# Graph attention over 100000 edges followed by a per-node MLP

A Trainium2 kernel in raw Bass, and a series of changes to it. Each change is traced through the code, then its result is given.

The kernel projects 6250 normalised node rows in 49 tiles of 128, gathers and sums attention messages over the edges into the table `t["agg"]`, and then runs `finish`. `finish` walks the nodes in 13 chunks, twelve of four tiles and one of a single tile, with two slots for `x`, `agg`, `y`, `res` and `picks`. The sync engine loads and stores, the vector engine runs `front`, `choose` and `tail`, gpsimd adds `res`, the tensor engine runs the transposes, two layers over six `layer` buffers and a third into `y3`, and the scalar engine applies the Relu steps and square roots. The compute steps raise counting semaphores in `d`, the loads and stores raise `s_in` and `s_out`, and each consumer waits for the count that its chunk number implies.

## The inputs

The reference program's inputs, by name, type and shape:

~~~text
x: float32 [6250, 512]
src: int32 [100000]
dst: int32 [100000]
edge_attr_8: float32 [100000, 8]
L0_gnn_W: float32 [512, 512]
L0_gnn_b: float32 [512]
L0_gnn_w_att_src: float32 [8, 64]
L0_gnn_w_att_dst: float32 [8, 64]
L0_ffn_Wa: float32 [3, 160, 160]
L0_ffn_ba: float32 [3, 160]
L0_ffn_Ws: float32 [3, 160, 160]
L0_ffn_bs: float32 [3, 160]
~~~

## The kernel

This version passes the check below. Parts that the changes do not touch are left out, as marked.

~~~python
from contextlib import ExitStack
import concourse.bass as bass
import numpy as np
from concourse import mybir
F32 = mybir.dt.float32
I32 = mybir.dt.int32
BF16 = mybir.dt.bfloat16
ALU = mybir.AluOpType
ACT = mybir.ActivationFunctionType
AX = mybir.AxisListType.X
P = 128
N, D, HEADS, E = 6250, 512, 8, 100000
HD = D // HEADS
SLOPE = 0.2
EPS = 1e-5
NODE_TILES = -(-N // P)
NODES = NODE_TILES * P
ROWS = NODES + P
NOWHERE = NODES
DC = D // P
ROW = D + HEADS
GROUP = 7
GROUPS = -(-E // (P * GROUP))
EDGE_TILES = GROUPS * GROUP
TINY = 1e-30
FAR = 1 << 20
LOWEST = -3e38
SAFE_WIDTH = 64.0
RMAX = bass.bass_isa.ReduceOp.max
GE = 160
REM = GE - P
RESULT, CARRY_OUT = 100, 101
NIB_A, NIB_B, OP_ADD_IN, OP_SUB_IN = 0, 1, 35, 36
X_OP_ADD, X_OP_SUB = 105, 106
OPS_AT = 16
PAIRS = OPS_AT + 18
COMBOS = [(0, 0), (0, 1), (1, 0), (1, 1)]
OUTS = 6
CHUNK = 4
CHUNKS = NODE_TILES // CHUNK
# ... lines 41 to 48 left out
def reused(turn, slots=2):
    return not (isinstance(turn, int) and turn < slots)
def dma_count(turn, slot, slots=2):
    if isinstance(turn, int):
        return 16 * ((turn - slot) // slots + 1)
    return (turn - slot) * (16 // slots) + 16
def wait_alone(eng, semaphore, value, went_on):
    eng.wait_ge(semaphore, value)
    eng.sem_inc(went_on, 1)
# ... lines 58 to 61 left out
def split3(eng_wait, d, whole, hi, mid, lo, rest):
    nc_vector, wait = eng_wait
    nc_vector.tensor_copy(hi, whole).then_inc(d["hi"], 1)
    wait(d["hi"], 1)
    nc_vector.tensor_tensor(rest, whole, hi, ALU.subtract).then_inc(d["rest"], 1)
    wait(d["rest"], 1)
    nc_vector.tensor_copy(mid, rest).then_inc(d["mid"], 1)
    wait(d["mid"], 1)
    nc_vector.tensor_tensor(rest, rest, mid, ALU.subtract).then_inc(d["rest"], 1)
    wait(d["rest"], 2)
    nc_vector.tensor_copy(lo, rest).then_inc(d["lo"], 1)
def project(nc, top, banks, t, keep):
    with ExitStack() as ctx:
        def sb(name, shape, dt=F32):
            return ctx.enter_context(nc.sbuf_tensor(name, shape, dt))
        def sem(name):
            return top.enter_context(nc.semaphore(name))
# ... lines 79 to 117 left out
        CONSTS = 6 * 16
        last = NODE_TILES - 1
        with nc.Block() as block:
            @block.sync
            def _(sp):
                def store(n, s):
                    sp.wait_ge(s_esrc, n + 1)
                    sp.dma_start(t["h"][bass.ds(n * P, P), :], hrow[:, s, :]).then_inc(s_out[s], 16)
                def load(n, s):
                    if reused(n):
                        sp.wait_ge(s_xn, n - 1)
                    sp.dma_start(xt[:, s, :], t["x"][bass.ds(n * P, P), :]).then_inc(s_x[s], 16)
                load(0, 0)
                load(1, 1)
                sp.dma_start(keep["ident"][:, :], t["ident"]).then_inc(s_const, 16)
                sp.dma_start(wt[:, :, :], t["wt"].rearrange("(c p) n -> p c n", p=P)).then_inc(s_const, 16)
                sp.dma_start(bias3[:, :], t["bias3"]).then_inc(s_const, 16)
                sp.dma_start(pick3[:, :], t["pick3"]).then_inc(s_const, 16)
                sp.dma_start(w_src[:, :], t["w_src"]).then_inc(s_const, 16)
                sp.dma_start(w_dst[:, :], t["w_dst"]).then_inc(s_const, 16)
                for name in ("src", "dst", "dist"):
                    sp.dma_start(keep[name][:, :, :], t[name]).then_inc(s_edges, 16)
                sp.wait_ge(s_zero, 1)
                for table in (t["h"], t["agg"]):
                    sp.dma_start(table[NODES:ROWS, :], zeros[:, :]).then_inc(s_ztab, 16)
                for n, s in turns(sp, NODE_TILES):
                    if reused(n):
                        load(n, s)
                    if reused(n, 3):
                        store(n - 3, 1 - s)
                    sp.dma_start(t["agg"][bass.ds(n * P, P), :], zeros[:, :]).then_inc(s_ztab, 16)
                store(last - 2, 0)
                store(last - 1, 1)
                store(last, 0)
                sp.wait_ge(s_out[0], dma_count(last, 0))
                sp.wait_ge(s_out[1], dma_count(last - 1, 1))
                sp.wait_ge(s_ztab, 16 * (NODE_TILES + 2))
                sp.wait_ge(s_edges, 3 * 16)
            @block.gpsimd
            def _(pool):
                nc.gpsimd.memset(zeros[:, :], 0.0).then_inc(s_zero, 1)
                nc.gpsimd.memset(ones3[:, :], 1.0).then_inc(s_set, 1)
                pool.wait_ge(s_const, CONSTS)
                for n, s in turns(pool, NODE_TILES):
                    pool.wait_ge(s_row, n + 1)
                    if reused(n):
                        pool.wait_ge(s_edst, n - 1)
                    nc.gpsimd.tensor_tensor(prod_dst[:, s, :], hrow[:, s, 0:D], w_dst[:, :],
                                            ALU.mult).then_inc(s_pdst, 1)
            @block.vector
            def _(dve):
                def normalise(n, s):
# ... lines 170 to 182 left out
                    nc.vector.tensor_scalar(xn[:, s, :], xt[:, s, :], mean_var[:, s, 0:1], rstd[:, s, :],
                                            ALU.subtract, ALU.mult).then_inc(s_xn, 1)
                def scores(n, s):
                    dve.wait_ge(s_leak, n + 1)
# ... lines 187 to 197 left out
                    nc.vector.tensor_reduce(hrow[:, s, D:ROW], prod_src[:, :].rearrange("p (h d) -> p h d", h=HEADS),
                                            AX, ALU.add).then_inc(s_esrc, 1)
                    dve.wait_ge(s_pdst, n + 1)
                    nc.vector.tensor_reduce(keep["edst"][:, bass.ds(n * HEADS, HEADS)],
                                            prod_dst[:, s, :].rearrange("p (h d) -> p h d", h=HEADS), AX,
                                            ALU.add).then_inc(s_edst, 1)
                dve.wait_ge(s_const, CONSTS)
                split3((nc.vector, dve.wait_ge), parts, bias3[:, :], bias_part[0][:, :], bias_part[1][:, :],
# ... lines 206 to 209 left out
                for i in (1, 2):
                    dve.wait_ge(s_bias, i)
                    nc.vector.scalar_tensor_tensor(bias_sum[i][:, :], bias_part[i][:, :], pick3[:, i:i + 1],
                                                   bias_sum[i - 1][:, :], ALU.mult, ALU.add).then_inc(s_bias, 1)
                for n, s in turns(dve, NODE_TILES):
                    normalise(n, s)
# ... lines 216 to 220 left out
            def _(pe):
                def gemm(n, s):
                    pe.wait_ge(s_xnT, n + 1)
                    if reused(n):
                        pe.wait_ge(s_row, n - 1)
                    nc.tensor.matmul(ps_h[s][:, :], ones3[:, :], bias_sum[2][:, :], start=True, stop=False)
                    for c in range(DC):
                        mm = nc.tensor.matmul(ps_h[s][:, :], xnT[:, s, c * P:(c + 1) * P], wt[:, c, :],
                                              start=False, stop=(c == DC - 1))
                    mm.then_inc(s_h, 1)
                def transpose(n, s):
                    pe.wait_ge(s_xn, n + 1)
                    if reused(n):
                        pe.wait_ge(s_xnT, n - 1)
                    for c in range(DC):
                        tr = nc.tensor.transpose(ps_t[s][:, c * P:(c + 1) * P], xn[:, s, c * P:(c + 1) * P],
                                                 keep["ident"][:, :])
                    tr.then_inc(s_tr, 1)
                pe.wait_ge(s_const, CONSTS)
                pe.wait_ge(s_set, 1)
                pe.wait_ge(s_bias, 3)
                for n, s in turns(pe, NODE_TILES):
                    transpose(n, s)
                    if reused(n, 1):
                        gemm(n - 1, 1 - s)
                gemm(last, 0)
            @block.scalar
            def _(act):
                def leaky(n, s):
                    act.wait_ge(s_h, n + 1)
                    if reused(n):
                        act.wait_ge(s_row, n - 1)
                    nc.scalar.activation(leak[:, s, :], ps_h[s][:, :], ACT.Copy, scale=SLOPE).then_inc(s_leak, 1)
                def sqrt(n, s):
                    act.wait_ge(s_ve, n + 1)
                    if reused(n):
                        act.wait_ge(s_rstd, n - 1)
                    nc.scalar.activation(std[:, s, :], var_eps[:, s, :], ACT.Sqrt).then_inc(s_std, 1)
                def keep_src(n, s):
                    act.wait_ge(s_esrc, n + 1)
                    nc.scalar.activation(keep["esrc"][:, bass.ds(n * HEADS, HEADS)], hrow[:, s, D:ROW], ACT.Copy
                                         ).then_inc(s_kept, 1)
                sqrt(0, 0)
                for n, s in turns(act, NODE_TILES):
                    act.wait_ge(s_tr, n + 1)
                    if reused(n):
                        act.wait_ge(s_h, n - 1)
                    nc.scalar.activation(xnT[:, s, :], ps_t[s][:, :], ACT.Copy).then_inc(s_xnT, 1)
                    if not (isinstance(n, int) and n == last):
                        sqrt(n + 1, 1 - s)
                    if reused(n):
                        keep_src(n - 2, s)
                    if reused(n, 1):
                        leaky(n - 1, 1 - s)
                leaky(last, 0)
                keep_src(last - 1, 1)
                keep_src(last, 0)
def attend_any(nc, top, banks, t, keep, branch_semaphores):
    with ExitStack() as ctx:
        def sb(name, shape, dt=F32):
            return ctx.enter_context(nc.sbuf_tensor(name, shape, dt))
        def sem(name):
            branch_semaphores.append(top.enter_context(nc.semaphore(name)))
# ... lines 284 to 325 left out
        with nc.Block() as block:
            @block.sync
            def _(sp):
                sp.dma_start(before[:, :], t["before"]).then_inc(s_load, 16)
            @block.gpsimd
            def _(pool):
                def gather(out, table, idx, semaphore):
                    pool.indirect_dma_start(out=out[:, :], out_offset=None, in_=table[:, :],
                                            in_offset=bass.IndirectOffsetOnAxis(ap=idx[:, :], axis=0)
                                            ).then_inc(semaphore, 16)
                def scatter(table, row, semaphore):
                    pool.indirect_dma_start(out=table[:, :],
                                            out_offset=bass.IndirectOffsetOnAxis(ap=put_idx[:, :], axis=0),
                                            in_=row[:, :], in_offset=None, bounds_check=ROWS - 1,
                                            oob_is_err=False).then_inc(semaphore, 16)
                for n in edge_turns(pool):
                    wait_alone(pool, s_src, n + 1, s_pool_on)
                    gather(grow, t["h"], src_idx, s_g)
                    wait_alone(pool, s_dst, n + 1, s_pool_on)
                    gather(arow, t["agg"], dst_idx, s_a)
                    gather(mrow, t["maxima"], dst_idx, s_m)
                    pool.wait_ge(s_put, n + 1)
                    wait_alone(pool, done["anew"], 2 * (n + 1), s_pool_on)
                    scatter(t["agg"], anew, s_ap)
                    scatter(t["maxima"], mnew, s_mp)
                    pool.wait_ge(s_ap, 16 * (n + 1))
                    pool.wait_ge(s_mp, 16 * (n + 1))
            @block.vector
            def _(dve):
                dve.wait_ge(s_load, 16)
                def heads(ap):
                    return ap.rearrange("p (h d) -> p h d", h=HEADS)
                for n in edge_turns(dve):
# ... lines 359 to 361 left out
                    if reused(n, 1):
                        dve.wait_ge(s_mp, 16 * n)
                        dve.wait_ge(s_ap, 16 * n)
                    nc.vector.tensor_copy(src_idx[:, :], src[:, bass.ds(n, 1)]).then_inc(s_src, 1)
                    nc.vector.tensor_copy(dst_idx[:, :], dst[:, bass.ds(n, 1)]).then_inc(s_dst, 1)
                    nc.vector.tensor_copy(dcol[:, :], dst[:, bass.ds(n, 1)]).then_inc(s_dc, 1)
                    dve.wait_ge(s_dc, n + 1)
                    nc.vector.tensor_copy(dst_wide[:, :], dcol[:, 0:1].to_broadcast([P, P])
# ... lines 370 to 406 left out
                    nc.vector.tensor_tensor(diffs[:, 0:HEADS], mrow[:, 0:HEADS], mnew[:, 0:HEADS],
                                            ALU.subtract).then_inc(done["diffs"], 1)
                    nc.vector.tensor_tensor(diffs[:, HEADS:2 * HEADS], e[:, :], mnew[:, 0:HEADS],
                                            ALU.subtract).then_inc(done["diffs"], 1)
                    dve.wait_ge(done["exps"], n + 1)
                    step("coef", nc.vector.tensor_tensor(
# ... lines 413 to 430 left out
            def _(act):
                for n in edge_turns(act):
                    act.wait_ge(done["diffs"], 2 * (n + 1))
                    nc.scalar.activation(exps[:, :], diffs[:, :], ACT.Exp).then_inc(done["exps"], 1)
            @block.tensor
            def _(pe):
                for n in edge_turns(pe):
                    pe.wait_ge(done["dst_wide"], n + 1)
                    nc.tensor.transpose(wide_t[:, 0:P], dst_wide[:, :], keep["ident"][:, :]
                                        ).then_inc(done["dstT"], 1)
                    pe.wait_ge(done["e_wide"], n + 1)
                    for h in range(HEADS):
                        k = h % (HEADS // 2)
                        last = nc.tensor.transpose(e_t[h // (HEADS // 2)][:, k * P:(k + 1) * P], e_wide[:, h, :],
                                                   keep["ident"][:, :])
                    last.then_inc(done["eT"], 1)
                    pe.wait_ge(done["msg"], n + 1)
                    nc.tensor.matmul(sums[:, :], same[:, :], msg[:, :], start=True, stop=True)
                    nc.tensor.matmul(weights[:, 0:HEADS], same[:, :], exps[:, HEADS:2 * HEADS], start=True,
                                     stop=True).then_inc(done["sums"], 1)
def prepare(nc, top, banks, t, keep):
    with ExitStack() as ctx:
        def sb(name, shape, dt=F32):
            return ctx.enter_context(nc.sbuf_tensor(name, shape, dt))
        def sem(name):
            return top.enter_context(nc.semaphore(name))
# ... lines 457 to 479 left out
        with nc.Block() as block:
            @block.sync
            def _(sp):
                sp.wait_ge(d["ed_copies"], 2)
                sp.wait_ge(d["zero_rows"], 3)
                sp.dma_start(t["maxima"].rearrange("(n p) c -> p n c", p=P), maxima[:, :, :]).then_inc(s_tab, 16)
                sp.wait_ge(parts["lo"], 1)
                sp.dma_start(t["shifts"].rearrange("(n p) c -> p n c", p=P),
                             shifts3[:, :, :, :].rearrange("p n q c -> p n (q c)")).then_inc(s_tab, 16)
                sp.wait_ge(s_tab, 32)
            @block.gpsimd
            def _(pool):
                pool.wait_ge(d["base"], 1)
                nc.gpsimd.partition_broadcast(keep["bases"][:, :], base_row[:, :]).then_inc(s_bases, 1)
                pool.wait_ge(d["rel_max"], 1)
                pool.wait_ge(d["esrc_max"], 1)
                pool.wait_ge(d["negated"], 2)
                nc.gpsimd.partition_all_reduce(reach[:, :], spread[:, :], P, RMAX).then_inc(s_all, 1)
            @block.vector
            def _(dve):
# ... lines 500 to 526 left out
                nc.vector.tensor_tensor(steps[:, :], keep["bases"][:, 1:], keep["bases"][:, 0:GROUPS - 1],
                                        ALU.subtract).then_inc(d["steps"], 1)
                dve.wait_ge(s_all, 1)
                dve.wait_ge(d["steps"], 1)
# ... lines 531 to 552 left out
def attend_windows(nc, top, banks, t, keep, branch_semaphores):
    with ExitStack() as ctx:
        def sb(name, shape, dt=F32):
            return ctx.enter_context(nc.sbuf_tensor(name, shape, dt))
        def sem(name):
            return branch_semaphores.pop() if branch_semaphores else top.enter_context(nc.semaphore(name))
# ... lines 559 to 593 left out
        def filled(g, slot, per):
            return (g - slot) * (per // S3) + per
# ... lines 596 to 607 left out
        def old(g):
            return reused(g, S3)
        with nc.Block() as block:
            @block.sync
            def _(sp):
                sp.dma_start(node_no[:, :], t["node_no"]).then_inc(s_no, 16)
                def load_window(g, s):
                    base = sp.value_load(keep["bases_int"][0:1, bass.ds(g, 1)], min_val=0, max_val=NODES)
                    if old(g):
                        sp.wait_ge(d["edge_dst"], g - 2)
                    sp.dma_start(window[:, s, :], t["shifts"][bass.ds(base, P), :]).then_inc(s_win[s], 48)
                def store(g, s):
                    base = sp.value_load(keep["bases_int"][0:1, bass.ds(g, 1)], min_val=0, max_val=NODES)
                    if isinstance(g, int) and g == 0:
                        sp.wait_ge(d["evac"], 1)
                        sp.wait_ge(d["evac_w"], 1)
                    else:
                        sp.wait_ge(d["carried"], g)
                    sp.dma_start(t["agg"][bass.ds(base, P), :], summed[:, s, :]).then_inc(s_put[s], 48)
                def load_carry(g, s):
                    if isinstance(g, int) and g == 0:
                        return
                    base = sp.value_load(keep["bases_int"][0:1, bass.ds(g, 1)], min_val=0, max_val=NODES)
                    if reused(g):
                        sp.wait_ge(d["carried"], g - 1)
                    before = (s - 1) % S3
                    sp.wait_ge(s_put[before], filled(g - 1, before, 48))
                    sp.dma_start(carry[:, :], t["agg"][bass.ds(base, 1), :]).then_inc(s_carry, 16)
                for u, slot in rounds(sp, 4):
                    stage(u, slot, 0, load_window)
                    stage(u, slot, 4, load_carry)
                    stage(u, slot, 4, store)
                for g in range(GROUPS - S3, GROUPS):
                    sp.wait_ge(s_put[g % S3], filled(g, g % S3, 48))
            @block.gpsimd
            def _(pool):
                for g, s in rounds(pool, 0):
                    wait_alone(pool, s_idx, g + 1, s_pool_on)
                    if old(g):
                        wait_alone(pool, d["msg"], g - 2, s_pool_on)
                    for j in range(GROUP):
                        pool.indirect_dma_start(
                            out=gathered[:, s, j, :], out_offset=None, in_=t["h"][:, :],
                            in_offset=bass.IndirectOffsetOnAxis(ap=src_idx[:, s, j:j + 1], axis=0)
                        ).then_inc(s_g[s], 48)
            @block.vector
            def _(dve):
# ... lines 655 to 661 left out
                def scores(g, s):
                    dve.wait_ge(s_g[s], filled(g, s, 48 * GROUP))
                    dve.wait_ge(d["edge_dst"], g + 1)
                    nc.vector.tensor_reduce(
                        at_dst[:, :, :], edge_dst[:, 0:GROUP * 6 * HEADS]
                        .rearrange("p (j q c) -> p j c q", j=GROUP, q=3), AX, ALU.add).then_inc(d["at_dst"], 1)
                    dve.wait_ge(d["at_dst"], g + 1)
                    nc.vector.tensor_tensor(score[:, :, :], gathered[:, s, :, D:ROW], at_dst[:, :, 0:HEADS],
                                            ALU.add).then_inc(d["score"], 1)
                    dve.wait_ge(d["score"], g + 1)
                    nc.vector.scalar_tensor_tensor(leaky[:, :, :], score[:, :, :], SLOPE, score[:, :, :], ALU.mult,
# ... lines 673 to 735 left out
                def transpose(g, s):
                    pe.wait_ge(d["member16"], g + 1)
                    if not (isinstance(g, int) and g == 0):
                        pe.wait_ge(d["memberT"], g)
                    for j in range(GROUP):
                        last = nc.tensor.transpose(member_t[:, j * P:(j + 1) * P], member16[:, s, j, :],
                                                   ident16[:, :])
                    last.then_inc(d["member_t"], 1)
# ... lines 744 to 771 left out
                def copy(out, in_):
                    return nc.scalar.activation(out, in_, ACT.Copy)
# ... lines 774 to 813 left out
def finish(nc, top, banks, t, keep):
    with ExitStack() as ctx:
        def sb(name, shape, dt=F32):
            return ctx.enter_context(nc.sbuf_tensor(name, shape, dt))
        def sem(name):
            return top.enter_context(nc.semaphore(name))
        C = CHUNK
# ... lines 821 to 875 left out
        per_chunk = ("wsum rsum x1 var_eps std rstd res best first ops_hi ops_rest ops_mid ops_rest2 ops_lo "
                     "feats_nibbles flags both m_add all "
                     "m_sub active active2 feats_t featsT mm h1 h2 y3 v3 added subbed value clipped shifted "
                     "rounded carry carried").split()
        per_tile = "scaled stats mean_var y hits hot placed".split()
        d = {k: sem("fin_" + k) for k in per_chunk + per_tile}
        def chunks(eng):
            for c in range(4):
                yield c, c % 2, C
            with eng.Fori(2, CHUNKS // 2) as i:
                yield 2 * i, 0, C
                yield 2 * i + 1, 1, C
            yield CHUNKS, 0, NODE_TILES - CHUNKS * C
        LAST = NODE_TILES - CHUNKS * C
        def is_last(c):
            return isinstance(c, int) and c == CHUNKS
        with nc.Block() as block:
            @block.sync
            def _(sp):
                for name, tile in (("w1", w1), ("w1_pick", w1_pick), ("w2", w2), ("w3", w3), ("b2", b2), ("b3", b3),
                                   ("countdown", countdown), ("digits", digits)):
                    whole = tile[:, :, :] if len(tile.shape) == 3 else tile[:, :]
                    sp.dma_start(whole, t[name]).then_inc(s_w, 16)
                def load(c, s, k):
                    if reused(c):
                        wait_alone(sp, d["res"], c - 1, s_sp_on)
                    rows = bass.ds(c * (C * P), k * P)
                    sp.dma_start(x[:, s, 0:k, :], t["x"][rows, :].rearrange("(k p) n -> p k n", p=P)
                                 ).then_inc(s_in[s], 16)
                    sp.dma_start(agg[:, s, 0:k, :], t["agg"][rows, :].rearrange("(k p) n -> p k n", p=P)
                                 ).then_inc(s_in[s], 16)
                def store(c, s, k):
                    wait_alone(sp, d["placed"], c * C + k, s_sp_on)
                    wait_alone(sp, d["carried"], c + 1, s_sp_on)
                    if k == C:
                        sp.dma_start(t["out"][bass.ds(c * (C * P), C * P), :].rearrange("(k p) n -> p k n", p=P),
                                     res[:, s, :, :]).then_inc(s_out[s], 16)
                    else:
                        rows = N - CHUNKS * C * P
                        sp.dma_start(t["out"][N - rows:N, :], res[0:rows, s, 0, :]).then_inc(s_out[s], 16)
                for c, s, k in chunks(sp):
                    load(c, s, k)
                    if reused(c, 3):
                        store(c - 3, 1 - s, C)
                store(CHUNKS - 2, 0, C)
                store(CHUNKS - 1, 1, C)
                store(CHUNKS, 0, NODE_TILES - CHUNKS * C)
                sp.wait_ge(s_out[0], dma_count(CHUNKS, 0))
                sp.wait_ge(s_out[1], dma_count(CHUNKS - 1, 1))
            @block.gpsimd
            def _(pool):
                for c, s, k in chunks(pool):
                    pool.wait_ge(d["y"], c * C + k)
                    if reused(c):
                        pool.wait_ge(s_out[s], dma_count(c - 2, s))
                    nc.gpsimd.tensor_tensor(res[:, s, 0:k, :], x[:, s, 0:k, :], y[:, s, 0:k, :], ALU.add
                                            ).then_inc(d["res"], 1)
            @block.scalar
            def _(act):
                def sqrt(c, k):
                    act.wait_ge(d["var_eps"], c + 1)
                    nc.scalar.activation(std[:, 0:k], var_eps[:, 0:k], ACT.Sqrt).then_inc(d["std"], 1)
                def features(c, k):
                    w = k * P
                    act.wait_ge(d["feats_t"], c + 1)
                    if reused(c, 1):
                        act.wait_ge(d["mm"], 10 * (c - 1) + 5)
                    nc.scalar.activation(featsT[:, 0:w], feats_t[0:PAIRS, 0:w], ACT.Copy).then_inc(d["featsT"], 1)
                def relu1(c, k):
                    w = k * P
                    for g in range(5):
                        act.wait_ge(d["mm"], 10 * c + g + 1)
                        nc.scalar.activation(h1[:, g, 0:w], layer[g][:, 0:w], ACT.Relu).then_inc(d["h1"], 1)
                def relu2(c, k, groups):
                    w = k * P
                    for g in groups:
                        act.wait_ge(d["mm"], 10 * c + 5 + g + 1)
                        if reused(c, 1):
                            act.wait_ge(d["y3"], c)
                        nc.scalar.activation(h2[:, g, 0:w], layer[(5 + g) % 6][:, 0:w], ACT.Relu,
                                             bias=b2[:, g:g + 1]).then_inc(d["h2"], 1)
                act.wait_ge(s_w, 8 * 16)
                nc.scalar.activation(ident16[:, :], keep["ident"][:, :], ACT.Copy).then_inc(s_i16, 1)
                sqrt(0, C)
                features(0, C)
                for c, s, k in chunks(act):
                    relu1(c, k)
                    if not is_last(c):
                        if isinstance(c, int) and c == CHUNKS - 1:
                            sqrt(c + 1, LAST)
                        else:
                            sqrt(c + 1, C)
                    relu2(c, k, (0, 1, 2))
                    if not is_last(c):
                        features(c + 1, LAST if isinstance(c, int) and c == CHUNKS - 1 else C)
                    relu2(c, k, (3, 4))
            @block.tensor
            def _(pe):
                def transpose(c, s, k):
                    for name in ("ops_hi", "ops_mid", "ops_lo"):
                        pe.wait_ge(d[name], c + 1)
                    if reused(c, 1):
                        pe.wait_ge(d["featsT"], c)
                    wait_alone(pe, d["feats_nibbles"], c + 1, s_pe_on)
                    for j in range(k):
                        last = nc.tensor.transpose(feats_t[0:PAIRS, j * P:(j + 1) * P], feats[:, s, j, :],
                                                   ident16[:, :])
                    last.then_inc(d["feats_t"], 1)
                def layer1(c, k):
                    w = k * P
                    pe.wait_ge(d["featsT"], c + 1)
                    for g in range(5):
                        if reused(c, 1):
                            pe.wait_ge(d["h2"], 5 * (c - 1) + min(g + 2, 5))
                        nc.tensor.matmul(layer[g][:, 0:w], w1_sum[2][:, g, :], featsT[:, 0:w], start=True,
                                         stop=True).then_inc(d["mm"], 1)
                def layer2(c, k, groups):
                    w = k * P
                    for g in groups:
                        bank = layer[(5 + g) % 6]
                        if g < 4:
                            pairs = ((g, g), (4 + g, 4))
                        else:
                            pairs = tuple((8 + i, i) for i in range(5))
                        for i, (weights, units) in enumerate(pairs):
                            last = nc.tensor.matmul(bank[:, 0:w], w2[:, weights, :], h1[:, units, 0:w],
                                                    start=(i == 0), stop=(i == len(pairs) - 1))
                        last.then_inc(d["mm"], 1)
                def layer3(c, k):
                    pe.wait_ge(d["h2"], 5 * (c + 1))
                    if reused(c, 1):
                        pe.wait_ge(d["v3"], c)
                    for j in range(k):
                        for g in range(5):
                            last = nc.tensor.matmul(y3[:, 8 * j:8 * j + 8], h2[:, g, j * P:(j + 1) * P],
                                                    w3[:, g, :], start=(g == 0), stop=(g == 4))
                    last.then_inc(d["y3"], 1)
                pe.wait_ge(s_w, 8 * 16)
                pe.wait_ge(s_ones, 2)
                pe.wait_ge(s_i16, 1)
                pe.wait_ge(s_w1, 3)
                transpose(0, 0, C)
                for c, s, k in chunks(pe):
                    layer1(c, k)
                    if reused(c, 1):
                        layer3(c - 1, C)
                    pe.wait_ge(d["h1"], 5 * (c + 1))
                    layer2(c, k, (0, 1, 2))
                    if not is_last(c):
                        transpose(c + 1, 1 - s, LAST if isinstance(c, int) and c == CHUNKS - 1 else C)
                    layer2(c, k, (3, 4))
                layer3(CHUNKS, LAST)
            @block.vector
            def _(dve):
                def front(c, s, k):
                    def need(name):
                        dve.wait_ge(d[name], c + 1)
                    def need_tiles(name):
                        dve.wait_ge(d[name], c * C + k)
                    loaded = 2 * dma_count(c, s) if isinstance(c, int) else (c - s) * 16 + 32
                    dve.wait_ge(s_in[s], loaded)
                    xk, ak = x[:, s, 0:k, :], agg[:, s, 0:k, :]
                    nc.vector.tensor_scalar_max(wsum[:, 0:k, :], ak[:, :, D:ROW], TINY).then_inc(d["wsum"], 1)
                    need("wsum")
                    nc.vector.reciprocal(rsum[:, 0:k, :], wsum[:, 0:k, :]).then_inc(d["rsum"], 1)
                    need("rsum")
# ... lines 1042 to 1045 left out
                    need_tiles("scaled")
                    nc.vector.tensor_tensor(xk, xk, ak[:, :, 0:D], ALU.add).then_inc(d["x1"], 1)
                    need("x1")
                    for j in range(k):
# ... lines 1050 to 1060 left out
                    for j in range(k):
                        nc.vector.tensor_scalar(y[:, s, j, :], x[:, s, j, :], mean_var[:, j, 0:1], rstd[:, j:j + 1],
                                                ALU.subtract, ALU.mult).then_inc(d["y"], 1)
                    need_tiles("y")
                    if reused(c):
# ... lines 1066 to 1068 left out
                    def spread(in_):
                        return in_.unsqueeze(2).to_broadcast([P, k, 3, 2])
                    codes = y[:, s, 0:k, X_OP_ADD:X_OP_SUB + 1]
                    nc.vector.tensor_copy(ops(0), spread(codes)).then_inc(d["ops_hi"], 1)
                    need("ops_hi")
                    nc.vector.tensor_tensor(ops_rest[:, 0:k, :], codes, ops(0)[:, :, 0, :], ALU.subtract
                                            ).then_inc(d["ops_rest"], 1)
                    need("ops_rest")
                    nc.vector.tensor_copy(ops(1), spread(ops_rest[:, 0:k, :])).then_inc(d["ops_mid"], 1)
                    need("ops_mid")
                    nc.vector.tensor_tensor(ops_rest[:, 0:k, :], ops_rest[:, 0:k, :], ops(1)[:, :, 0, :],
                                            ALU.subtract).then_inc(d["ops_rest2"], 1)
                    need("ops_rest2")
                    nc.vector.tensor_copy(ops(2), spread(ops_rest[:, 0:k, :])).then_inc(d["ops_lo"], 1)
                    for j in range(k):
                        nc.vector.scalar_tensor_tensor(hits[:, j, :], y[:, s, j, 16:80], 0.5, countdown[:, :],
                                                       ALU.is_gt, ALU.mult).then_inc(d["hits"], 1)
                    nc.vector.tensor_scalar(flags[:, 0:k, :], y[:, s, 0:k, 0:3], 0.5, None, ALU.is_gt
                                            ).then_inc(d["flags"], 1)
                    need_tiles("hits")
                    nc.vector.tensor_reduce(best[:, 0:k, :], hits[:, 0:k, :].rearrange("p k (f j) -> p k f j", j=16),
                                            AX, ALU.max).then_inc(d["best"], 1)
                    need("best")
                    nc.vector.tensor_scalar(first[:, 0:k, :], best[:, 0:k, :], -1.0, 16.0, ALU.mult, ALU.add
                                            ).then_inc(d["first"], 1)
                    need("first")
                    for j in range(k):
                        ins = nc.vector.scalar_tensor_tensor(
                            feats[:, s, j, 0:12].rearrange("p (w f) -> p w f", w=3),
                            best[:, j, :].unsqueeze(1).to_broadcast([P, 3, 4]), 0.0,
                            first[:, j, :].unsqueeze(1).to_broadcast([P, 3, 4]), ALU.is_gt, ALU.mult)
                    ins.then_inc(d["feats_nibbles"], 1)
                def choose(c, s, k):
                    def need(name):
                        dve.wait_ge(d[name], c + 1)
                    need("flags")
                    mark, add, sub = (flags[:, 0:k, i] for i in range(3))
                    nc.vector.tensor_tensor(picks[:, s, 0:k, 0], mark, add, ALU.mult).then_inc(d["m_add"], 1)
                    nc.vector.tensor_tensor(both[:, s, 0:k, 0], mark, sub, ALU.mult).then_inc(d["both"], 1)
                    need("both")
                    nc.vector.tensor_tensor(both[:, s, 0:k, 1], both[:, s, 0:k, 0], add, ALU.mult
                                            ).then_inc(d["all"], 1)
                    need("all")
                    nc.vector.tensor_tensor(picks[:, s, 0:k, 1], both[:, s, 0:k, 0], both[:, s, 0:k, 1],
                                            ALU.subtract).then_inc(d["m_sub"], 1)
                    need("m_sub")
                    need("m_add")
                    nc.vector.tensor_tensor(active[:, s, 0:k], picks[:, s, 0:k, 0], picks[:, s, 0:k, 1], ALU.add
                                            ).then_inc(d["active"], 1)
                    need("active")
                    nc.vector.tensor_scalar_mul(active2[:, s, 0:k], active[:, s, 0:k], 2.0).then_inc(d["active2"], 1)
                def tail(c, s, k):
                    def need(name):
                        dve.wait_ge(d[name], c + 1)
                    need("y3")
                    nc.vector.tensor_tensor(v3[:, 0:k, :], y3[:, 0:8 * k].rearrange("p (k o) -> p k o", o=8),
                                            b3[:, :].unsqueeze(1).to_broadcast([P, k, 8]), ALU.add
                                            ).then_inc(d["v3"], 1)
                    need("v3")
                    nc.vector.tensor_tensor(added[:, 0:k, :], v3[:, 0:k, 0:3],
                                            picks[:, s, 0:k, 0:1].to_broadcast([P, k, 3]), ALU.mult
                                            ).then_inc(d["added"], 1)
                    nc.vector.tensor_tensor(subbed[:, 0:k, :], v3[:, 0:k, 3:6],
                                            picks[:, s, 0:k, 1:2].to_broadcast([P, k, 3]), ALU.mult
                                            ).then_inc(d["subbed"], 1)
                    need("added")
                    need("subbed")
                    nc.vector.tensor_tensor(value[:, 0:k, :], added[:, 0:k, :], subbed[:, 0:k, :], ALU.add
# ... lines 1137 to 1167 left out
                       w1_part[2][:, :, :], w1_rest[:, :, :])
                dve.wait_ge(parts["lo"], 1)
                nc.vector.tensor_scalar(w1_sum[0][:, :, :], w1_part[0][:, :, :], w1_pick[:, 0:1], None, ALU.mult
                                        ).then_inc(s_w1, 1)
                for i in (1, 2):
                    dve.wait_ge(s_w1, i)
                    nc.vector.scalar_tensor_tensor(w1_sum[i][:, :, :], w1_part[i][:, :, :], w1_pick[:, i:i + 1],
                                                   w1_sum[i - 1][:, :, :], ALU.mult, ALU.add).then_inc(s_w1, 1)
                front(0, 0, C)
                choose(0, 0, C)
                for c, s, k in chunks(dve):
                    if not is_last(c):
                        after = LAST if isinstance(c, int) and c == CHUNKS - 1 else C
                        front(c + 1, 1 - s, after)
                    if reused(c, 1):
                        tail(c - 1, 1 - s, C)
                    if not is_last(c):
                        choose(c + 1, 1 - s, after)
                tail(CHUNKS, 0, LAST)
ROUNDER = 1.5 * 2.0 ** 23
SHAPES = {
    "x": (NODES, D), "wt": (D, D), "bias3": (3, D), "pick3": (3, 3), "w_src": (P, D), "w_dst": (P, D), "ident": (P, P),
    "src": (P, GROUPS, GROUP), "dst": (P, GROUPS, GROUP), "node_no": (P, P), "dist": (P, EDGE_TILES, HEADS), "before": (P, P),
    "w1": (PAIRS, 5, P), "w1_pick": (PAIRS, 3), "w2": (P, 13, P), "w3": (P, 5, 8), "b2": (P, 5), "b3": (P, 8),
    "countdown": (P, 64), "digits": (P, 2, 16),
}
def program(nc, t):
    with ExitStack() as top:
        def sb(name, shape, dt=F32):
            return top.enter_context(nc.sbuf_tensor("k_" + name, shape, dt))
        keep = {
# ... lines 1199 to 1206 left out
            "ident": top.enter_context(nc.sbuf_tensor("ident", [P, P], F32)),
            "esrc": top.enter_context(nc.sbuf_tensor("esrc", [P, NODE_TILES * HEADS], F32)),
            "edst": top.enter_context(nc.sbuf_tensor("edst", [P, NODE_TILES * HEADS], F32)),
        }
        banks = [top.enter_context(nc.psum_tensor(f"bank{i}", [P, 512], F32)) for i in range(8)]
        t["h"] = nc.dram_tensor("table_h", (ROWS, ROW), F32).ap()
        t["agg"] = nc.dram_tensor("table_agg", (ROWS, ROW), F32).ap()
        t["maxima"] = nc.dram_tensor("table_maxima", (ROWS, 2 * HEADS), F32).ap()
        t["shifts"] = nc.dram_tensor("table_shifts", (ROWS, 6 * HEADS), BF16).ap()
# ... lines 1216 to 1224 left out
def layout(x, src, dst, edge_attr_8, L0_gnn_W, L0_gnn_b, L0_gnn_w_att_src, L0_gnn_w_att_dst,
# ... lines 1226 to 1275 left out
    a["countdown"] = np.broadcast_to(np.tile(16.0 - np.arange(16), 4).astype(np.float32), (P, 64))
    a["digits"] = np.broadcast_to(np.arange(16).astype(np.float32), (P, 2, 16))
    return a
def kernel(**inputs):
# ... lines 1280 to 1285 left out
    for name, shape in SHAPES.items():
        assert arrays["in_" + name].shape == shape, name
        dt = mybir.dt.from_np(arrays["in_" + name].dtype)
        t[name] = nc.dram_tensor("in_" + name, shape, dt, kind="ExternalInput").ap()
    t["out"] = nc.dram_tensor("out", (N, D), F32, kind="ExternalOutput").ap()
# ... lines 1291 to 1293 left out
~~~

## The check

Each version is built for the chip and then run in the instruction-level simulator with its race detector on. The run must end, and the outputs must be finite and agree with the reference within bounds. A version can fail by a data race (a PSUM bank conflict among them), a semaphore race, a deadlock, NaN or inf, wrong values, a read of memory that it has not written, or a refusal by the build. The simulator fills memory that was never written with NaN and refuses most reads of bytes that still belong to an earlier tile.

## Change 1, to the kernel above

~~~diff
--- before.py
+++ after.py
@@ -897,12 +897,14 @@
                     whole = tile[:, :, :] if len(tile.shape) == 3 else tile[:, :]
                     sp.dma_start(whole, t[name]).then_inc(s_w, 16)
                 def load(c, s, k):
+                    rows = bass.ds(c * (C * P), k * P)
+                    if reused(c):
+                        wait_alone(sp, d["x1"], c - 1, s_sp_on)
+                    sp.dma_start(agg[:, s, 0:k, :], t["agg"][rows, :].rearrange("(k p) n -> p k n", p=P)
+                                 ).then_inc(s_in[s], 16)
                     if reused(c):
                         wait_alone(sp, d["res"], c - 1, s_sp_on)
-                    rows = bass.ds(c * (C * P), k * P)
                     sp.dma_start(x[:, s, 0:k, :], t["x"][rows, :].rearrange("(k p) n -> p k n", p=P)
-                                 ).then_inc(s_in[s], 16)
-                    sp.dma_start(agg[:, s, 0:k, :], t["agg"][rows, :].rearrange("(k p) n -> p k n", p=P)
                                  ).then_inc(s_in[s], 16)
                 def store(c, s, k):
                     wait_alone(sp, d["placed"], c * C + k, s_sp_on)
@@ -924,6 +926,25 @@
                 sp.wait_ge(s_out[1], dma_count(CHUNKS - 1, 1))
             @block.gpsimd
             def _(pool):
+                def choose(c, s, k):
+                    def need(name):
+                        pool.wait_ge(d[name], c + 1)
+                    need("flags")
+                    mark, add, sub = (flags[:, 0:k, i] for i in range(3))
+                    nc.gpsimd.tensor_tensor(picks[:, s, 0:k, 0], mark, add, ALU.mult).then_inc(d["m_add"], 1)
+                    nc.gpsimd.tensor_tensor(both[:, s, 0:k, 0], mark, sub, ALU.mult).then_inc(d["both"], 1)
+                    need("both")
+                    nc.gpsimd.tensor_tensor(both[:, s, 0:k, 1], both[:, s, 0:k, 0], add, ALU.mult
+                                            ).then_inc(d["all"], 1)
+                    need("all")
+                    nc.gpsimd.tensor_tensor(picks[:, s, 0:k, 1], both[:, s, 0:k, 0], both[:, s, 0:k, 1],
+                                            ALU.subtract).then_inc(d["m_sub"], 1)
+                    need("m_sub")
+                    need("m_add")
+                    nc.gpsimd.tensor_tensor(active[:, s, 0:k], picks[:, s, 0:k, 0], picks[:, s, 0:k, 1], ALU.add
+                                            ).then_inc(d["active"], 1)
+                    need("active")
+                    nc.gpsimd.tensor_tensor(active2[:, s, 0:k], active[:, s, 0:k], active[:, s, 0:k], ALU.add).then_inc(d["active2"], 1)
                 for c, s, k in chunks(pool):
                     pool.wait_ge(d["y"], c * C + k)
                     if reused(c):
~~~

The change makes `load` in `finish` fetch `agg` before `x`, gating the `agg` load on `d["x1"]` and the `x` load on `d["res"]`, and defines a `choose` function in the gpsimd block. Two things are to be checked: whether `d["x1"]` at `c - 1` follows every access to the `agg` slot being refilled, and whether `front` passes its `s_in[s]` wait only after both loads have landed.

The slot `c % 2` was last used by chunk `c - 2`. In `front`, `wsum` reads `ak[:, :, D:ROW]`, and `x1` reads `ak[:, :, 0:D]` after `need("wsum")` and `need_tiles("scaled")`. Each chunk raises `d["x1"]` once, so `c - 1` counts chunks 0 to `c - 2`; for chunk 2 the awaited 1 is the `x1` of chunk 0. The last printed use of `ak` is thus complete before the refill. The `x` load keeps its wait on `d["res"]`, which gpsimd raises on reading `x[:, s, 0:k, :]`, after waiting for `d["y"]`.

Each load adds 16, so a chunk adds 32 in either order. `front` awaits 32 for chunks 0 and 1, 64 for 2 and 3, and `(c - s) * 16 + 32` in the loop, 96 for chunk 4. By the Trainium skill's "DMA: Bandwidth & Descriptors", only the full count shows that all data landed. No later load can fill it early: `load(c + 2)` needs the `x1` that follows this very wait.

`x1` precedes `y`, and `y` precedes `res`, so the new wait closes no circle. The gpsimd `choose` is never called.

Verdict: it passes the check.

Result: the version passed the check.

## Change 2, to the kernel above

~~~diff
--- before.py
+++ after.py
@@ -887,6 +887,7 @@
                 yield 2 * i + 1, 1, C
             yield CHUNKS, 0, NODE_TILES - CHUNKS * C
         LAST = NODE_TILES - CHUNKS * C
+        ORDER1 = (4, 0, 1, 2, 3)
         def is_last(c):
             return isinstance(c, int) and c == CHUNKS
         with nc.Block() as block:
@@ -943,8 +944,8 @@
                     nc.scalar.activation(featsT[:, 0:w], feats_t[0:PAIRS, 0:w], ACT.Copy).then_inc(d["featsT"], 1)
                 def relu1(c, k):
                     w = k * P
-                    for g in range(5):
-                        act.wait_ge(d["mm"], 10 * c + g + 1)
+                    for i, g in enumerate(ORDER1):
+                        act.wait_ge(d["mm"], 10 * c + i + 1)
                         nc.scalar.activation(h1[:, g, 0:w], layer[g][:, 0:w], ACT.Relu).then_inc(d["h1"], 1)
                 def relu2(c, k, groups):
                     w = k * P
@@ -984,14 +985,15 @@
                 def layer1(c, k):
                     w = k * P
                     pe.wait_ge(d["featsT"], c + 1)
-                    for g in range(5):
-                        if reused(c, 1):
-                            pe.wait_ge(d["h2"], 5 * (c - 1) + min(g + 2, 5))
+                    for g in ORDER1:
+                        if reused(c, 1) and g < 4:
+                            pe.wait_ge(d["h2"], 5 * (c - 1) + g + 2)
                         nc.tensor.matmul(layer[g][:, 0:w], w1_sum[2][:, g, :], featsT[:, 0:w], start=True,
                                          stop=True).then_inc(d["mm"], 1)
                 def layer2(c, k, groups):
                     w = k * P
                     for g in groups:
+                        pe.wait_ge(d["h1"], 5 * c + min(g + 2, 5))
                         bank = layer[(5 + g) % 6]
                         if g < 4:
                             pairs = ((g, g), (4 + g, 4))
@@ -1001,15 +1003,17 @@
                             last = nc.tensor.matmul(bank[:, 0:w], w2[:, weights, :], h1[:, units, 0:w],
                                                     start=(i == 0), stop=(i == len(pairs) - 1))
                         last.then_inc(d["mm"], 1)
-                def layer3(c, k):
-                    pe.wait_ge(d["h2"], 5 * (c + 1))
-                    if reused(c, 1):
-                        pe.wait_ge(d["v3"], c)
-                    for j in range(k):
+                def layer3(c, k, tiles):
+                    if tiles[0] == 0:
+                        pe.wait_ge(d["h2"], 5 * (c + 1))
+                        if reused(c, 1):
+                            pe.wait_ge(d["v3"], c)
+                    for j in tiles:
                         for g in range(5):
                             last = nc.tensor.matmul(y3[:, 8 * j:8 * j + 8], h2[:, g, j * P:(j + 1) * P],
                                                     w3[:, g, :], start=(g == 0), stop=(g == 4))
-                    last.then_inc(d["y3"], 1)
+                    if tiles[-1] == k - 1:
+                        last.then_inc(d["y3"], 1)
                 pe.wait_ge(s_w, 8 * 16)
                 pe.wait_ge(s_ones, 2)
                 pe.wait_ge(s_i16, 1)
@@ -1018,13 +1022,18 @@
                 for c, s, k in chunks(pe):
                     layer1(c, k)
                     if reused(c, 1):
-                        layer3(c - 1, C)
-                    pe.wait_ge(d["h1"], 5 * (c + 1))
-                    layer2(c, k, (0, 1, 2))
+                        layer3(c - 1, C, (0, 1))
+                    layer2(c, k, (0,))
+                    if reused(c, 1):
+                        layer3(c - 1, C, (2,))
+                    layer2(c, k, (1,))
+                    if reused(c, 1):
+                        layer3(c - 1, C, (3,))
+                    layer2(c, k, (2,))
                     if not is_last(c):
                         transpose(c + 1, 1 - s, LAST if isinstance(c, int) and c == CHUNKS - 1 else C)
                     layer2(c, k, (3, 4))
-                layer3(CHUNKS, LAST)
+                layer3(CHUNKS, LAST, range(LAST))
             @block.vector
             def _(dve):
                 def front(c, s, k):
~~~

The change runs `layer1` and `relu1` in the order `ORDER1`, makes `layer2` wait on `d["h1"]` per group, and interleaves the tiles of `layer3` with `layer2`. Two things are to be checked: whether each `d["h1"]` count covers the `h1` units read and the `layer` bank overwritten, and whether `layer[4]` has been drained when `layer1` rewrites it without a `d["h2"]` wait.

`relu1` raises `d["h1"]` to `5c + 1` for unit 4, then `5c + 2` to `5c + 5` for units 0 to 3. `layer2` awaits `5c + 2`, 3, 4, 5, 5. Group 0 reads units 0 and 4, group 1 reads 1 and 4, group 2 reads 2 and 4, group 3 has all five, and so has group 4. The Trainium skill's "PSUM — Partial Sum Buffer" has the scalar queue strict FIFO and matmuls completing in program order, so counts name units. Groups 1 to 4 overwrite `layer[0]` to `layer[3]`, drained at `5c + 2` to `5c + 5`. Group 0 overwrites `layer[5]`, drained by the earlier chunk's first `relu2`, inside the `5(c - 1) + 2` that `layer1` awaited.

`(5 + g) % 6` gives 5, 0, 1, 2, 3, so only `layer1` writes `layer[4]`. Its reader raised `d["h1"]` to `5(c - 1) + 1`, and the previous `layer2` had already awaited `5(c - 1) + 5`.

The split `layer3` waits only at tile 0 and raises `d["y3"]` only at tile `k - 1`. `relu2` awaits that; the groups issued before it need only `relu1`.

Verdict: it passes the check.

Result: the version passed the check.

## Change 3, on top of change 2

~~~diff
--- before.py
+++ after.py
@@ -925,12 +925,32 @@
                 sp.wait_ge(s_out[1], dma_count(CHUNKS - 1, 1))
             @block.gpsimd
             def _(pool):
+                def choose(c, s, k):
+                    def need(name):
+                        pool.wait_ge(d[name], c + 1)
+                    need("flags")
+                    mark, add, sub = (flags[:, 0:k, i] for i in range(3))
+                    nc.gpsimd.tensor_tensor(picks[:, s, 0:k, 0], mark, add, ALU.mult).then_inc(d["m_add"], 1)
+                    nc.gpsimd.tensor_tensor(both[:, s, 0:k, 0], mark, sub, ALU.mult).then_inc(d["both"], 1)
+                    need("both")
+                    nc.gpsimd.tensor_tensor(both[:, s, 0:k, 1], both[:, s, 0:k, 0], add, ALU.mult
+                                            ).then_inc(d["all"], 1)
+                    need("all")
+                    nc.gpsimd.tensor_tensor(picks[:, s, 0:k, 1], both[:, s, 0:k, 0], both[:, s, 0:k, 1],
+                                            ALU.subtract).then_inc(d["m_sub"], 1)
+                    need("m_sub")
+                    need("m_add")
+                    nc.gpsimd.tensor_tensor(active[:, s, 0:k], picks[:, s, 0:k, 0], picks[:, s, 0:k, 1], ALU.add
+                                            ).then_inc(d["active"], 1)
+                    need("active")
+                    nc.gpsimd.tensor_tensor(active2[:, s, 0:k], active[:, s, 0:k], active[:, s, 0:k], ALU.add).then_inc(d["active2"], 1)
                 for c, s, k in chunks(pool):
                     pool.wait_ge(d["y"], c * C + k)
                     if reused(c):
                         pool.wait_ge(s_out[s], dma_count(c - 2, s))
                     nc.gpsimd.tensor_tensor(res[:, s, 0:k, :], x[:, s, 0:k, :], y[:, s, 0:k, :], ALU.add
                                             ).then_inc(d["res"], 1)
+                    choose(c, s, k)
             @block.scalar
             def _(act):
                 def sqrt(c, k):
@@ -1092,6 +1112,8 @@
                     for j in range(k):
                         nc.vector.scalar_tensor_tensor(hits[:, j, :], y[:, s, j, 16:80], 0.5, countdown[:, :],
                                                        ALU.is_gt, ALU.mult).then_inc(d["hits"], 1)
+                    if reused(c, 1):
+                        dve.wait_ge(d["active2"], c)
                     nc.vector.tensor_scalar(flags[:, 0:k, :], y[:, s, 0:k, 0:3], 0.5, None, ALU.is_gt
                                             ).then_inc(d["flags"], 1)
                     need_tiles("hits")
@@ -1107,28 +1129,10 @@
                             best[:, j, :].unsqueeze(1).to_broadcast([P, 3, 4]), 0.0,
                             first[:, j, :].unsqueeze(1).to_broadcast([P, 3, 4]), ALU.is_gt, ALU.mult)
                     ins.then_inc(d["feats_nibbles"], 1)
-                def choose(c, s, k):
-                    def need(name):
-                        dve.wait_ge(d[name], c + 1)
-                    need("flags")
-                    mark, add, sub = (flags[:, 0:k, i] for i in range(3))
-                    nc.vector.tensor_tensor(picks[:, s, 0:k, 0], mark, add, ALU.mult).then_inc(d["m_add"], 1)
-                    nc.vector.tensor_tensor(both[:, s, 0:k, 0], mark, sub, ALU.mult).then_inc(d["both"], 1)
-                    need("both")
-                    nc.vector.tensor_tensor(both[:, s, 0:k, 1], both[:, s, 0:k, 0], add, ALU.mult
-                                            ).then_inc(d["all"], 1)
-                    need("all")
-                    nc.vector.tensor_tensor(picks[:, s, 0:k, 1], both[:, s, 0:k, 0], both[:, s, 0:k, 1],
-                                            ALU.subtract).then_inc(d["m_sub"], 1)
-                    need("m_sub")
-                    need("m_add")
-                    nc.vector.tensor_tensor(active[:, s, 0:k], picks[:, s, 0:k, 0], picks[:, s, 0:k, 1], ALU.add
-                                            ).then_inc(d["active"], 1)
-                    need("active")
-                    nc.vector.tensor_scalar_mul(active2[:, s, 0:k], active[:, s, 0:k], 2.0).then_inc(d["active2"], 1)
                 def tail(c, s, k):
                     def need(name):
                         dve.wait_ge(d[name], c + 1)
+                    need("active2")
                     need("y3")
                     nc.vector.tensor_tensor(v3[:, 0:k, :], y3[:, 0:8 * k].rearrange("p (k o) -> p k o", o=8),
                                             b3[:, :].unsqueeze(1).to_broadcast([P, k, 8]), ALU.add
@@ -1183,15 +1187,12 @@
                     nc.vector.scalar_tensor_tensor(w1_sum[i][:, :, :], w1_part[i][:, :, :], w1_pick[:, i:i + 1],
                                                    w1_sum[i - 1][:, :, :], ALU.mult, ALU.add).then_inc(s_w1, 1)
                 front(0, 0, C)
-                choose(0, 0, C)
                 for c, s, k in chunks(dve):
                     if not is_last(c):
                         after = LAST if isinstance(c, int) and c == CHUNKS - 1 else C
                         front(c + 1, 1 - s, after)
                     if reused(c, 1):
                         tail(c - 1, 1 - s, C)
-                    if not is_last(c):
-                        choose(c + 1, 1 - s, after)
                 tail(CHUNKS, 0, LAST)
 ROUNDER = 1.5 * 2.0 ** 23
 SHAPES = {
~~~

The change moves `choose` from the vector engine to gpsimd after each `res` addition, and adds `d["active2"]` waits to `front` and `tail`. Two things are to be checked: whether the `d["active2"]` wait in `front` and gpsimd's `s_out[s]` wait can always be met without a cycle, and whether `choose` rewrites a slot of `picks`, `active` and `active2` only after `tail` has read it.

`front(c)` awaits `d["active2"]` at `c`, raised by `choose(c - 1)` behind `res` of chunk `c - 1`, which needs `store(c - 3)`. For `front(3)` that is `store(0)`. The sync engine issues it after `load(3)`, which needs `d["res"]` at 2; chunk 1's `res` has no `s_out` wait. `store(0)` needs `tail(0)`, issued in vector turn 1, while `front(3)` comes in turn 2. In general `tail(c - 3)` stands one turn before `front(c)`, so no circle closes. `tail(12)` needs 13, behind `store(10)`, which follows the sync loop and needs only the earlier `tail(10)`.

By the Trainium skill's "GPSIMD Engine Reference", consecutive gpsimd instructions are no barrier between its cores. `choose` waits on `both`, `all`, `m_sub`, `m_add` and `active`, so `active2` comes after every read of `flags` and every write of `picks`.

`choose(c)` reuses the slot of chunk `c - 2`. In `tail`, `added` and `subbed` read `picks`, and `value` needs both. gpsimd has passed `s_out[s]` for `store(c - 2)`, itself issued only after `d["placed"]` and `d["carried"]` counted that chunk's finished results.

Verdict: it passes the check.

Result: the version passed the check.

## Change 4, on top of change 3

~~~diff
--- before.py
+++ after.py
@@ -898,12 +898,14 @@
                     whole = tile[:, :, :] if len(tile.shape) == 3 else tile[:, :]
                     sp.dma_start(whole, t[name]).then_inc(s_w, 16)
                 def load(c, s, k):
+                    rows = bass.ds(c * (C * P), k * P)
+                    if reused(c):
+                        wait_alone(sp, d["x1"], c - 1, s_sp_on)
+                    sp.dma_start(agg[:, s, 0:k, :], t["agg"][rows, :].rearrange("(k p) n -> p k n", p=P)
+                                 ).then_inc(s_in[s], 16)
                     if reused(c):
                         wait_alone(sp, d["res"], c - 1, s_sp_on)
-                    rows = bass.ds(c * (C * P), k * P)
                     sp.dma_start(x[:, s, 0:k, :], t["x"][rows, :].rearrange("(k p) n -> p k n", p=P)
-                                 ).then_inc(s_in[s], 16)
-                    sp.dma_start(agg[:, s, 0:k, :], t["agg"][rows, :].rearrange("(k p) n -> p k n", p=P)
                                  ).then_inc(s_in[s], 16)
                 def store(c, s, k):
                     wait_alone(sp, d["placed"], c * C + k, s_sp_on)
~~~

The change makes `load` in `finish` fetch `agg` first, after a wait on `d["x1"]`, and then `x`, after the wait on `d["res"]`. Two things are to be checked: whether `d["x1"]` at `c - 1` follows every read and write of the `agg` slot being refilled, and whether the `s_in[s]` count awaited in `front` is reached only when both loads of that chunk have landed.

Chunk `c` refills the `agg` slot of chunk `c - 2`. That chunk's load had landed before `wsum` read it, because `front` waits on `s_in[s]` first. `x1` reads `ak[:, :, 0:D]` only after `need("wsum")` and after `d["scaled"]` reaches `c * C + k` for its own chunk. One increment of `d["x1"]` per chunk makes `c - 1` the completion for chunk `c - 2`, such as 3 for `load(4)`. The printed uses of the slot are then over.

A chunk puts 16 on `s_in[s]` from `agg` and 16 from `x`. `front` awaits 32 times the number of chunks loaded into the slot, which needs both loads whichever is issued first. The next load into the slot cannot add to that count, since it awaits the `x1` that follows the `s_in[s]` wait.

In `front`, `x1` stands ahead of the `d["active2"]` wait, so it does not depend on `choose` of the previous chunk. `d["res"]` at `c - 1` needs `y` of chunk `c - 2` and `store(c - 4)`, which the sync engine issued after `load(c - 1)`. Neither wait needs anything behind `load(c)`.

Verdict: it passes the check.

Result: the version passed the check.
